# A change to a kernel

A Trainium2 kernel in raw Bass. Each change is traced through the code before it is run; then its result is given, and at the end why.

## The inputs

From the reference program:

~~~python
kernel_name = 'mk_gnn_ffn_d1_gnn_r8_9b7e7c'
~~~

The reference program's inputs, by name, type and shape:

~~~text
x: float32 [1250, 768]
src: int32 [21250]
dst: int32 [21250]
L0_gnn_W1: float32 [1024, 768]
L0_gnn_att_src1: float32 [8, 128]
L0_gnn_att_dst1: float32 [8, 128]
L0_gnn_b1: float32 [1024]
L0_gnn_W2: float32 [768, 1024]
L0_gnn_att_src2: float32 [1, 768]
L0_gnn_att_dst2: float32 [1, 768]
L0_gnn_b2: float32 [768]
L0_ffn_fc1_w: float32 [384, 768]
L0_ffn_fc1_b: float32 [384]
L0_ffn_fc2_w: float32 [768, 384]
L0_ffn_fc2_b: float32 [768]
L0_ffn_gate_pair: float32 [6, 2, 768]
L0_ffn_atom_in_w: float32 [5, 384, 768]
L0_ffn_atom_in_b: float32 [5, 384]
L0_ffn_atom_out_w: float32 [5, 768, 384]
L0_ffn_atom_out_b: float32 [5, 768]
L0_ffn_balance_bias: float32 [6, 2]
~~~

## The kernel

This version passes the check below. Parts that the changes do not touch are left out, as marked.

~~~python
from contextlib import ExitStack
import concourse.bass as bass
from concourse import mybir
F32 = mybir.dt.float32
F32R = mybir.dt.float32r
F16 = mybir.dt.float16
I32 = mybir.dt.int32
ACT = mybir.ActivationFunctionType
ALU = mybir.AluOpType
RMAX = bass.bass_isa.ReduceOp.max
N, D = 1250, 768
H, C = 8, 128
HC = H * C
FH = 384
NE = 21250
NP = 125
NT = N // NP
NG = NT // 2
GW = 2 * NP
# ... lines 20 to 32 stand in the diff
NCLS, NATOM = 6, 5
TOK = 32
QW = D // 4
UNIT0, PIECE = 256, 128
# ... lines 37 to 45 left out
PIECES = [0, 834, 1667, 2500]
# ... lines 47 to 49 left out
FUSED = NT - 2
# ... lines 51 to 53 left out
WH = HC + 2 * H
THIRDS = ((6, 0, 352), (7, 352, 704), (5, 704, WH))
HALVES = ((6, 0, 512), (7, 512, HC))
LAST_HALVES = ((4, 0, 512), (7, 512, HC))
LOGIT0 = HC - 704
# ... lines 59 to 71 left out
def ds(start, size):
    return bass.ds(start, size)
# ... lines 74 to 109 left out
def gnn_ffn_kernel(nc, x, src_cols, dst_cols, dst_rows, W1, W1T, as1T, ad1T, b1c, W2, W2T, as2T, ad2T,
                   b2, fc1T, fc1b, fc2T, fc2b, gate_pair, atom_inT, atom_inb, atom_outT, atom_outb,
                   balance, out):
    h1_d = nc.dram_tensor("h1_scratch", (N, HC), F32).ap()
    row_d = nc.dram_tensor("src_logit_rows", (H, 2, N), F32).ap()
    lc_d = nc.dram_tensor("log_count_scratch", (N, N), F32).ap()
    rden_d = nc.dram_tensor("reciprocal_scratch", (NT, H, NP), F32).ap()
    ctx = ExitStack()
    with ctx:
        def sb(name, shape, dt=F32, where=ctx):
            return where.enter_context(nc.sbuf_tensor(name, shape, dt))
        def sem(name):
            return ctx.enter_context(nc.semaphore(name))
        ident = sb("ident", [128, 128])
        zeros16 = sb("zeros16", [NP, 128], F16)
# ... lines 125 to 129 left out
        nad1 = sb("nad1", [NP, H, NT])
        nad2 = sb("nad2", [NP, NT])
        b1_sb = sb("b1_sb", [C, H])
        fc1b_sb = sb("fc1b_sb", [128, KF])
# ... lines 134 to 140 stand in the diff
        w_ctx = ExitStack()
        w2n_sb = sb("w2n_sb", [128, KD, HC], F32, w_ctx)
        w_ctx.close()
        w_ctx = ExitStack()
        atom_w = [sb(f"atom_w{i}", [128, KD * FH], F32, w_ctx) for i in range(2)]
        tok_ctx = ExitStack()
        gp = sb("gp", [NCLS, 2, D], F32, tok_ctx)
        tok_ctx.close()
        tok_ctx = ExitStack()
        bo = sb("bo", [NCLS, 2, D], F32, tok_ctx)
        tok_ctx.close()
        tok_ctx = ExitStack()
        cw = sb("cw", [NCLS, 2, D], F32, tok_ctx)
        tok_ctx.close()
        w_ctx.close()
        w_ctx = ExitStack()
        w2_sb = sb("w2_sb", [128, KC, D + 2], F32, w_ctx)
        w_ctx.close()
        w2_lo = sb("w2_lo", [128, KC, D + 2], F32R)
        two_ctx = ExitStack()
        h2_hi = sb("h2_hi", [NP, NT, D], F32R, two_ctx)
        x5 = sb("x5", [NP, D], F32, two_ctx)
        lo_ctx = ExitStack()
        h1Tt_lo = [sb(f"h1Tt_lo{p}", [C, H, NP], F32R, lo_ctx) for p in range(2)]
        rdT = [sb(f"rdT{p}", [C, H, NP], F32, lo_ctx) for p in range(2)]
        lo_ctx.close()
        atom_w.append(sb("atom_w2", [128, KD * FH], F32, two_ctx))
        whole = ExitStack()
        gT = sb("gT", [128, KF, GW], F32, whole)
        whole.close()
        gT_lo = sb("gT_lo", [128, KF, GW], F32R, two_ctx)
        tok_x = sb("tok_x", [NCLS, D], F32, two_ctx)
        tokT = sb("tokT", [128, KD, TOK], F32, two_ctx)
        two_ctx.close()
        early = ExitStack()
        pad0 = sb("pad0", [NP, 6 * N], F32, early)
        wrow1 = sb("wrow1", [2 * H, D], F32, early)
        srci = sb("srci", [CE, NCH], I32, early)
        dsti = sb("dsti", [CE, NCH], I32, early)
        srcf = sb("srcf", [CE, NCH], F32, early)
        dstf = sb("dstf", [CE, NCH], F32, early)
        qa = sb("qa", [CE, NCH], F32, early)
        qb = sb("qb", [CE, NCH], F32, early)
        qc = sb("qc", [CE, NCH], F32, early)
        dsr = sb("dsr", [NS, 2 * CE], I32, early)
        cmin = sb("cmin", [NS, 2], F32, early)
        cmax = sb("cmax", [NS, 2], F32, early)
        tlo = sb("tlo", [NS, NW], F32, early)
        cidx = sb("cidx", [NS, 2, 2], F32, early)
        a2 = sb("a2", [NS, 2, NW], F32, early)
# ... lines 191 to 225 stand in the diff
        whole = ExitStack()
        w1_sb = sb("w1_sb", [128, KD, WH], F32, whole)
        whole.close()
        w1_lo = sb("w1_lo", [128, KD, WH], F32R, p1)
        xn[1] = sb("xn1", [NP, D], F32, p1)
        xT_hi = [sb(f"xT_hi{p}", [128, KD, NP], F32R, p1) for p in range(2)]
        whole = ExitStack()
# ... lines 233 to 240 stand in the diff
        cols = [sb(f"cols{p}", [NP, 2 * H], F32, p1) for p in range(2)]
        p1.close()
        p3 = ExitStack()
        asb = [sb("asb0", [128, 2, N], F32, p3), None]
        L = [sb(f"L{r}", [NP, N], F32, p3) for r in range(RING)]
        PT_lo = [sb(f"PT_lo{p}", [NP, GW], F32R, p3) for p in range(2)]
# ... lines 247 to 255 left out
        once = ExitStack()
        rdA = [sb(f"rdA{p}", [C, H, NP], F32, once) for p in range(2)]
        once.close()
        asb[1] = sb("asb1", [128, 2, N], F32, p3)
        h1p_hi = [sb(f"h1p_hi{q}", [NP, 2, C], F32R, p3) for q in range(2)]
        h1p_lo = [sb(f"h1p_lo{q}", [NP, 2, C], F32R, p3) for q in range(2)]
        PT_hi = [sb(f"PT_hi{p}", [NP, 2, GW], F32R, p3) for p in range(2)]
        PT_diff = [sb(f"PT_diff{p}", [NP, GW], F32R, p3) for p in range(2)]
        pad3 = sb("pad3", [128, 476], F32, p3)
        PT = [sb(f"PT{s}", [NP, NT, GW], F32, p3) for s in range(2)]
        once = ExitStack()
        sb("pad_hT", [C, (H - 1) * N], F32, once)
        wrow2 = sb("wrow2", [2, HC], F32, once)
        once.close()
        hT = sb("hT", [C, H, N], F32, p3)
        p3.close()
        p4 = ExitStack()
        w2_ctx = ExitStack()
        w2_hi = sb("w2_hi", [128, KC, D + 2], F32R, w2_ctx)
        w2_ctx.close()
        x2 = [sb(f"x2_{j}", [NP, D], F32, p4) for j in range(2)]
        fc1_sb = sb("fc1_sb", [128, KD, FH], F32, p4)
        whole = ExitStack()
        fc2_sb = sb("fc2_sb", [128, KF, D], F32, whole)
        whole.close()
# ... lines 281 to 314 left out
        PT5_hi = sb("PT5_hi", [NP, NT, GW], F32R, p4)
        PT5_lo = sb("PT5_lo", [NP, NT, GW], F32R, p4)
# ... lines 317 to 319 left out
        gT_hi = sb("gT_hi", [128, KF, GW], F32R, p4)
        p4.close()
        bank = [ctx.enter_context(nc.psum_tensor(f"bank{b}", [128, 512], F32)) for b in range(8)]
# ... lines 323 to 333 left out
        logit_full, logit_rows, column_full, logit_done, h1_full, h1_out = (
            sem(n) for n in ("logit_full", "logit_rows", "column_full", "logit_done", "h1_full", "h1_out"))
        h1_stored = [sem(f"h1_stored{p}") for p in range(2)]
        rows_stored = sem("rows_stored")
# ... lines 338 to 346 stand in the diff
        nmr_ready, asb_first = sem("nmr_ready"), sem("asb_first")
        as1c_out, row1_full, row1_out = sem("as1c_out"), sem("row1_full"), sem("row1_out")
        head_first = sem("head_first")
# ... lines 350 to 384 left out
        def _(sp):
# ... lines 386 to 388 left out
            def store_lc(t):
                sp.wait_ge(lc_done, t + 1)
                flat = lc_d.rearrange("n m -> (n m)")[t * NP * N:(t + 1) * NP * N]
                for a, b in ROWS:
                    sp.dma_start(flat.rearrange("(w p r) -> p w r", w=SUB, p=NP)[a:b, :, :],
                                 LCw[t % 2][a:b, :].rearrange("p (w r) -> p w r", w=SUB)).then_inc(lc_stored[t % 2], 16)
# ... lines 395 to 430 left out
            def load_logits(q, h, b):
                c0, c1 = PIECES[b:b + 2]
                row = row_d[ds(h, 1), :, :].rearrange("a b n -> a (b n)")[:, c0:c1]
                sp.dma_start(asb[q][:, :, :].rearrange("p b n -> p (b n)")[:, c0:c1],
                             row.to_broadcast([128, c1 - c0])).then_inc(asb_in[q], 16)
# ... lines 436 to 531 left out
            sp.dma_start(b2_sb[:, :], b2.to_broadcast([128, D])).then_inc(bias_in, 16)
            sp.dma_start(fc2b_sb[:, :], fc2b.to_broadcast([128, D])).then_inc(bias_in, 16)
# ... lines 534 to 567 left out
            for a, b in ROWS:
                sp.dma_start(out[N - GW + a:N - GW + b, :], x2f[0][a:b, :]).then_inc(out_stored[0], 16)
            sp.wait_ge(out_done[1], NG)
            for a, b in ROWS:
                sp.dma_start(out[N - NP + a:N - NP + b, 0:HALF], x2f[1][a:b, 0:HALF]).then_inc(out_stored[1], 16)
            sp.wait_ge(out_done[1], NG + 1)
            sp.dma_start(out[N - NP:N - NP + CUT, HALF:D], x2f[1][0:CUT, HALF:D]).then_inc(out_stored[1], 16)
# ... lines 575 to 578 left out
        def _(pool):
            pool.memset(ident[:, :], 0.0).then_inc(consts_made, 1)
            pool.wait_ge(consts_made, 1)
            pool.affine_select(out=ident[:, :], in_=ident[:, :], compare_op=ALU.not_equal, fill=1.0,
# ... lines 583 to 595 stand in the diff
                          allow_small_or_imprecise_dtypes=True).then_inc(consts_made, 1)
            pool.memset(powers[:, 0:1], -0.5).then_inc(powers_set, 1)
            pool.memset(powers[:, 1:4], 0.5).then_inc(powers_set, 1)
            def scale_by_sums(t):
                p = t % 2
                pool.wait_ge(sq_ready, t)
                pool.tensor_scalar(var[p][:, :], mv[p][:, 1:2], 1.0 / D, LN_EPS, ALU.mult, ALU.add).then_inc(rstd_ready, 1)
                pool.wait_ge(rstd_ready, 2 * t)
                pool.tensor_tensor(rstd[:, t:t + 1], var[p][:, :], powers[:, 0:1], ALU.pow).then_inc(rstd_ready, 1)
                if t not in CENTRED:
                    pool.wait_ge(rstd_ready, 2 * t + 1)
                    pool.wait_ge(xn_ready, 1)
                    pool.tensor_scalar(nmr[p][:, :], stats[p][:, 0, 0:1], rstd[:, t:t + 1], None, ALU.mult
# ... lines 609 to 619 left out
            pool.dma_start(row_d[:, :, ROWN:N], rows1[:, :, ROWN:N]).then_inc(rows_stored, 16)
# ... lines 621 to 623 left out
            def add_bias(n):
                pool.wait_ge(x5_in, TWO * (n + 1))
                pool.tensor_tensor(x5[:, :], x5[:, :], b2_sb[0:NP, :], ALU.add).then_inc(xb_done, 1)
            def start_out(n):
# ... lines 628 to 630 left out
                pool.tensor_tensor(x2f[j][:, :], x2[j][:, :], fc2b_sb[0:NP, :], ALU.add).then_inc(x2f_done[j], 1)
# ... lines 632 to 675 left out
        def _(act):
# ... lines 677 to 681 left out
            for k in range(0, KD, 2):
                act.dma_start(w1_sb[:, k:k + 2, 0:HC], W1T.rearrange("(k p) n -> p k n", p=128)[:, k:k + 2, :]
# ... lines 684 to 691 left out
            def first_turned():
                act.wait_ge(xt_full, 1)
                act.copy(xT_first[:, 0:4, :], bank[3][:, 0:4 * NP].rearrange("p (k n) -> p k n", k=4))
                act.copy(xT_first[:, 4:6, :], bank[4][:, 0:2 * NP].rearrange("p (k n) -> p k n", k=2)
# ... lines 696 to 704 left out
                act.copy(xT_hi[p][:, 4:6, :], bank[4][:, 0:2 * NP].rearrange("p (k n) -> p k n", k=2)
                         ).then_inc(xT_ready, 1)
            def log_counts(t):
# ... lines 708 to 714 stand in the diff
            def features_out(t):
                act.wait_ge(h1_full, t + 1)
                freed(act, h1_stored[t % 2], TWO * (t // 2))
                pieces = THIRDS if t < FUSED else LAST_HALVES if t == NT - 1 else HALVES
# ... lines 719 to 725 left out
                for b, c0, c1 in pieces:
                    c1 = min(c1, HC)
                    c = act.activation(h1st[t % 2][:, c0:c1], bank[b][0:NP, 0:c1 - c0], ACT.Copy, scale=scale)
                    if c0 != pieces[-1][1]:
# ... lines 730 to 760 left out
            def store_h1(t):
                act.wait_ge(h1_out, t + 1)
                for a, b in ROWS:
                    act.dma_start(h1_d[t * NP + a:t * NP + b, :], h1st[t % 2][a:b, :]).then_inc(h1_stored[t % 2], 16)
# ... lines 765 to 770 left out
            for k in range(KD):
                act.wait_ge(w1_in[k // 2], 16)
                act.copy(w1_hi[:, k, 0:HC], w1_sb[:, k, 0:HC]).then_inc(w1_hi_done, 1)
# ... lines 774 to 819 left out
            def evac(hh, k, first=False, last=False):
# ... lines 821 to 824 left out
                for b in range(5):
# ... lines 826 to 829 left out
                    if b == PART // 2 and not (first and k - lag < NG):
# ... lines 831 to 833 left out
                        act.copy(PT[(k - lag) % 2][:, PART + 1, :], turned[0:NP, GW:2 * GW]).then_inc(tb_evac, 1)
                    else:
                        act.copy(PT[(k - lag) % 2][:, 2 * b:2 * b + 2, :],
                                 turned[0:NP, 0:2 * GW].rearrange("p (s n) -> p s n", s=2)).then_inc(tb_evac, 1)
# ... lines 838 to 851 left out
            def sums_out(hh, k, first=False, last=False):
# ... lines 853 to 861 left out
                act.copy(hT[:, ds(h, 1), g * GW:(g + 1) * GW].rearrange("c h n -> c (h n)"),
                         bank[2 + (k - lag) % 2][:, 0:GW]).then_inc(agg_out, 1)
# ... lines 864 to 897 left out
            def tile_of_hT(p, i):
# ... lines 899 to 901 left out
                act.copy(h1Tt_hi[p][:, :, :], hT[:, :, ds((2 * i + p) * NP, NP)]).then_inc(tile_ready, 1)
# ... lines 903 to 938 left out
            def evac_5(i, first=False):
                for b in range(5):
# ... lines 941 to 943 left out
                    act.copy(PT5_hi[:, 2 * b:2 * b + 2, :],
                             bank[T5BANK[i][b]][0:NP, 0:2 * GW].rearrange("p (s n) -> p s n", s=2)).then_inc(tb_evac, 1)
# ... lines 946 to 984 left out
            def units_out(part):
                for c in range(0, len(UNITS[part]), 4):
                    rows, at0 = TOK * min(4, len(UNITS[part]) - c), c // 4 * PIECE
                    last = act.copy(pre[0:rows, at0:at0 + PIECE], bank[7][0:rows, UNIT0 + at0:UNIT0 + at0 + PIECE])
                last.then_inc(pre_done, 1)
# ... lines 990 to 1039 left out
            act.dma_start(out[N - NP + CUT:N, HALF:D], x2f[1][CUT:NP, HALF:D]).then_inc(out_stored[1], 16)
        @block.tensor
        def _(pe):
            def keep_busy(count):
                for _ in range(count):
                    pe.transpose(bank[3][:, 0:128], ident[:, :], ident[:, :])
            def spans_turned():
# ... lines 1047 to 1068 stand in the diff
                for b in range(3):
                    pe.matmul(bank[b][0:NP, 0:CLOSE], zeros16[:, 0:NP],
# ... lines 1071 to 1086 stand in the diff
            def turn(t):
                pe.wait_ge(xn_ready, t + 1)
                freed(pe, xT_ready, t)
                freed(pe, rows_out, t - 2)
                for k in range(KD):
                    b, c = (3, k) if k < 4 else (4, k - 4)
                    mm = pe.transpose(bank[b][:, c * NP:(c + 1) * NP], xn[t % 2][:, k * 128:(k + 1) * 128],
                                      ident[0:NP, 0:NP])
# ... lines 1095 to 1104 left out
            def logit_columns(t):
                pe.wait_ge(logit_rows, NT - FUSED)
                alone(pe)
                c0 = COLUMN0 + 2 * H * (t - FUSED)
                pe.transpose(bank[5][0:NP, c0:c0 + 2 * H], tile_rows[t % 2][:, :], ident[0:2 * H, 0:2 * H]
                             ).then_inc(column_full, 1)
            def logit_turn(t):
# ... lines 1112 to 1116 left out
                pe.transpose(bank[4][0:H, TURNED:TURNED + NP], cols[t % 2][:, 0:H], ident[0:NP, 0:NP]
                             ).then_inc(rows_full, 1)
            def spread_last(j):
                pe.wait_ge(as1c_out, j + 1)
                pe.wait_ge(xT_ready, NT)
                if j == 0:
                    pe.wait_ge(h1_out, FUSED)
                    pe.transpose(bank[3][0:NP, NP:2 * NP], cols[ROWT % 2][:, 0:1].to_broadcast([NP, NP]), ident[0:NP, 0:NP])
# ... lines 1125 to 1128 left out
            def products(t, parts=(0, 1, 2), pieces=None, count=None):
                whole = pieces in (None, THIRDS[2:])
# ... lines 1131 to 1169 left out
            def first_products():
                pe.wait_ge(xT_ready, 1)
                for k in range(KD):
                    pe.wait_ge(w1_in[k // 2], 16)
                    for b, c0, c1 in THIRDS:
                        c1 = min(c1, HC)
# ... lines 1176 to 1253 left out
            def turn_reciprocals(hh, k, first=False, last=False):
# ... lines 1255 to 1263 left out
                pe.transpose(bank[4][0:t1 - t0, 0:NP], rden[q][:, t0:t1], ident[0:NP, 0:NP]).then_inc(rden_turned, 1)
# ... lines 1265 to 1534 left out
            def ffn_down_last():
                terms = ((gT_hi, fc2_hi, gelu_done, 2 * (NG - 1) + 1), (gT_hi, fc2_lo, None, 0),
                         (gT_lo, fc2_hi, gelu_lower, NG))
                for ms in ((0, 1), (2,)):
                    for b in range(2):
                        for part, (rows, weights, made, before) in enumerate(terms):
                            for m in ms:
                                if made is not None and b == 0:
                                    pe.wait_ge(made, before + m + 1)
# ... lines 1544 to 1589 left out
        def _(dve):
            def first_statistics():
# ... lines 1592 to 1595 left out
                dve.wait_ge(stat_step, 1)
                alone(dve)
                dve.bn_aggr(mv[0][:, :], stats[0][:, :, :]).then_inc(stat_step, 1)
# ... lines 1599 to 1605 stand in the diff
            dve.tensor_reduce(cmax[:, :], chunks, mybir.AxisListType.X, ALU.max).then_inc(span_step, 1)
            dve.wait_ge(span_step, 2)
            dve.wait_ge(consts_made, 7)
            for j in range(2):
                s = dve.tensor_scalar(a2[:, j, :], tlo[:, :], float(WD - 1), cmin[:, j:j + 1], ALU.add, ALU.is_ge)
            s.then_inc(span_step, 1)
            dve.wait_ge(span_step, 3)
            for j in range(2):
                s = dve.scalar_tensor_tensor(a3[:, j, :], tlo[:, :], cmax[:, j:j + 1], a2[:, j, :], ALU.is_le, ALU.mult)
            s.then_inc(span_step, 1)
            dve.wait_ge(span_step, 4)
            for e in range(2):
                s = dve.tensor_scalar(v0[:, e, :], a3[:, 0, :], cidx[:, e, 0:1], None, ALU.mult)
            s.then_inc(span_step, 1)
            dve.wait_ge(span_step, 5)
            for e in range(2):
                s = dve.scalar_tensor_tensor(vv[:, e * NW:(e + 1) * NW], a3[:, 1, :], cidx[:, e, 1:2], v0[:, e, :],
                                             ALU.mult, ALU.max)
# ... lines 1624 to 1651 stand in the diff
                ins.then_inc(plan_step, 1)
                dve.wait_ge(plan_step, planned[0])
            then(dve.tensor_scalar(flat(nf), first, 1.0, -1.0, ALU.max, ALU.mult))
            then(dve.tensor_reduce(st[:, :], nf[:, :, :], mybir.AxisListType.X, ALU.min))
            then(dve.tensor_tensor(off[0][:, :, :], nf[:, :, :], wide(st), ALU.subtract))
            then(dve.tensor_scalar(flat(off[1]), flat(off[0]), 15.0, None, ALU.min))
            then(dve.tensor_tensor(sw[:, :, :], off[1][:, :, :], wide(st), ALU.add))
            then(dve.tensor_tensor(flat(need[0]), last, flat(sw), ALU.subtract))
# ... lines 1660 to 1701 stand in the diff
            def mend(t):
                dve.wait_ge(ln_done, t + 1)
                v = LCw[t % 2][:, :]
                dve.scalar_tensor_tensor(v, v, 1e30, v, ALU.mult, ALU.min).then_inc(lc_done, 1)
            def first_column_out():
                dve.wait_ge(first_logits, 1)
                dve.wait_ge(rstd_ready, 1)
                dve.tensor_scalar(cols[0][:, 0:H], bank[5][0:NP, LOGIT0:LOGIT0 + H], rstd[:, 0:1], None, ALU.mult)
                dve.tensor_scalar(nad1[:, :, 0], bank[5][0:NP, LOGIT0 + H:LOGIT0 + 2 * H], rstd[:, 0:1], SLOPE - 1.0,
                                  ALU.mult, ALU.mult).then_inc(col_done, 1)
            def column_scaled(t):
                dve.wait_ge(h1_out, t + 1)
                dve.tensor_scalar(nad1[:, :, t], cols[t % 2][:, H:2 * H], SLOPE - 1.0, None, ALU.mult).then_inc(col_done, 1)
            def rows_of(t):
# ... lines 1716 to 1718 left out
                dve.tensor_scalar(rows1[:, 1, t * NP:(t + 1) * NP], turned, SLOPE, None, ALU.mult).then_inc(rows_out, 1)
# ... lines 1720 to 1724 left out
            def last_rows():
                dve.wait_ge(logit_rows, NT - FUSED)
                for t in range(FUSED, NT):
                    source = tile_rows[t - FUSED][0:H, :]
                    dve.tensor_copy(rows1[:, 0, t * NP:(t + 1) * NP], source)
                    dve.tensor_scalar(rows1[:, 1, t * NP:(t + 1) * NP], source, SLOPE, None, ALU.mult
# ... lines 1731 to 1736 left out
            def logit_columns_out(t):
                j = t - FUSED
                c0 = COLUMN0 + 2 * H * j
                dve.wait_ge(column_full, NT - FUSED)
                dve.tensor_copy(as1c[:, j:j + 1], bank[5][0:NP, c0:c0 + 1]).then_inc(as1c_out, 1)
                dve.tensor_scalar(nad1[:, :, t], bank[5][0:NP, c0 + H:c0 + 2 * H], SLOPE - 1.0, None, ALU.mult
                                  ).then_inc(logit_done, 1)
            def row_last(j):
                dve.wait_ge(row1_full, j + 1)
                spread_tiles = ((ROWT, NP), (FUSED, 0)) if j == 0 else ((NT - 1, 0),)
                for t, c0 in spread_tiles:
                    dve.tensor_copy(asb[0][0:NP, 0, t * NP:(t + 1) * NP], bank[3 + j][0:NP, c0:c0 + NP])
                    r = dve.tensor_scalar(asb[0][0:NP, 1, t * NP:(t + 1) * NP], bank[3 + j][0:NP, c0:c0 + NP], SLOPE, None,
                                          ALU.mult)
# ... lines 1751 to 1755 left out
                    r = dve.tensor_copy(wrow2[:, c * 256:(c + 1) * 256], bank[4][32 * c:32 * c + 2, 0:256])
                r.then_inc(watt_done, 1)
            def watt2_out():
                dve.wait_ge(wattp, 4)
# ... lines 1760 to 1766 stand in the diff
            ahead = one_hots(0, *plan_of(0))
            dve.wait_ge(attz_set, 1)
            dve.wait_ge(att1_in, 16 * 2)
            spread = attz[:, :, :].rearrange("c h m -> c (h m)")
# ... lines 1771 to 1774 left out
            for k in range(KD):
# ... lines 1776 to 1780 left out
                dve.tensor_tensor(w1_lo[:, k, 0:HC], w1_sb[:, k, 0:HC], w1_hi[:, k, 0:HC].bitcast(F32),
# ... lines 1782 to 1790 left out
            dve.tensor_copy(w1_hi[:, :, HC:WH], turned).then_inc(watt_done, 1)
            dve.wait_ge(watt_done, 2)
            dve.tensor_tensor(w1_lo[:, :, HC:WH], turned, w1_hi[:, :, HC:WH].bitcast(F32), ALU.subtract
# ... lines 1794 to 1837 left out
            def reciprocals(hh, k, first=False, last=False):
# ... lines 1839 to 1843 left out
                dve.tensor_scalar(dn[q][:, t0:t1], den[q][:, t0:t1], EPS, None, ALU.add).then_inc(dn_done, 1)
                dve.wait_ge(dn_done, m + 1)
                dve.reciprocal(rden[q][:, t0:t1], dn[q][:, t0:t1]).then_inc(rden_ready, 1)
            def logits(hh, k, first=False, last=False):
                if last:
                    return
                for tiles in blocks(k, first):
                    for s in tiles:
# ... lines 1852 to 1861 left out
                        dve.scalar_tensor_tensor(L[s % RING][:, :], asb[q][0:NP, 1, :],
                                                 nad1[:, ds(h, 1), t:t + 1].rearrange("p h t -> p (h t)"),
                                                 asb[q][0:NP, 0, :], ALU.add, ALU.max).then_inc(stt_done, 1)
# ... lines 1865 to 1909 left out
            def scale(p, i):
# ... lines 1911 to 1917 left out
                dve.tensor_tensor(part, part, by[p][:, :, :], ALU.mult).then_inc(scaled, 1)
# ... lines 1919 to 1933 left out
            def h2_out(p, i):
                t = 2 * i + p
                dve.wait_ge(h2a_done, t + 1)
                last = bank[2 * p + 1]
# ... lines 1938 to 1944 left out
            def row_of(source, count, start, width):
                dve.wait_ge(row_full, count)
                dve.tensor_copy(as2[:, ds(start, width)], source[0:NP, 0:width]).then_inc(row_out, 1)
# ... lines 1948 to 1979 left out
            def reciprocals_5(i):
                dve.wait_ge(exp_done, NG * H + 2 * i + 2)
                dve.tensor_scalar(dn5[:, :], den5[:, :], EPS, None, ALU.add).then_inc(dn_done, 1)
                dve.wait_ge(dn_done, BATCHES + i + 1)
                dve.reciprocal(rden5[:, :], dn5[:, :]).then_inc(rden_ready, 1)
            def mask_5(n):
# ... lines 1986 to 1995 left out
                dve.tensor_scalar(nm5[:, j:j + 1], mx5[:, j:j + 1], FLOOR, -1.0, ALU.max, ALU.mult).then_inc(nm_ready, 1)
            def norm_5(i, j, first=False):
# ... lines 1998 to 2016 left out
                dve.tensor_scalar(var5[j][:, :], mv5[j][:, 1:2], LN_EPS, None, ALU.add).then_inc(ln_step, 1)
# ... lines 2018 to 2020 left out
                dve.tensor_scalar(y5[j][:, :], x2[j][:, :], mv5[j][:, 0:1], rstd5[j][:, 0:1],
                                  ALU.subtract, ALU.mult).then_inc(y_ready, 1)
# ... lines 2023 to 2158 left out
def kernel(**inputs):
# ... lines 2160 to 2192 left out
    for name, value in fed.items():
        value = np.ascontiguousarray(value)
        arrays[f"in_{name}"] = value
        args.append(nc.dram_tensor(f"in_{name}", value.shape, mybir.dt.from_np(value.dtype), kind="ExternalInput").ap())
# ... lines 2197 to 2200 left out
~~~

## The check

Each version is built for the chip and then run in the instruction-level simulator with its race detector on. The run must end, and the outputs must be finite and agree with the reference within bounds. A version can fail by a data race, a semaphore race, a deadlock, NaN or inf, wrong values, a read of memory that it has not written, or a refusal by the build. The simulator fills memory that was never written with NaN and refuses most reads of bytes that still belong to an earlier tile.

## Change 1, to the kernel above

~~~diff
--- before.py
+++ after.py
@@ -20,13 +20,15 @@
 CE = 125
 NCH = NE // CE
 NS = NCH // 2
-SUB = 5
+SUB = 10
+HW = SUB // 2
 NW = NT * SUB
-WD = N // NW
-TRIP = 3
+WD = 13
+TRIP = 2
 VISIT = 2 * TRIP - 1
 NTRIP = (NCH + VISIT - 1) // VISIT
-COLS = 2 * NCH + 4
+SPAN = NCH + 2
+PAIRS = 2 * SPAN
 CLOSE = 16
 KD, KC, KF = D // 128, HC // 128, FH // 128
 HALF = D // 2
@@ -134,7 +136,7 @@
         tiny = sb("tiny", [NP, 1])
         powers = sb("powers", [NP, 4])
         as1c = sb("as1c", [NP, 2])
-        plan = sb("plan", [1, 2 * NT], I32)
+        plan = sb("plan", [1, 4 * NT], I32)
         w_ctx = ExitStack()
         w1n_sb = sb("w1n_sb", [C, H, D], F32, w_ctx)
         w_ctx.close()
@@ -191,35 +193,34 @@
         a3 = sb("a3", [NS, 2, NW], F32, early)
         v0 = sb("v0", [NS, 2, NW], F32, early)
         vv = sb("vv", [NS, 2 * NW], F32, early)
-        vm = sb("vm", [2 * NW, 1], F32, early)
-        sixteens = sb("sixteens", [1, SUB], F32, early)
-        nf = sb("nf", [1, NT, SUB], F32, early)
-        st = sb("st", [1, NT], F32, early)
-        off = [sb(f"off{i}", [1, NT, SUB], F32, early) for i in range(2)]
-        sw = sb("sw", [1, NT, SUB], F32, early)
-        need = [sb(f"need{i}", [1, NT, SUB], F32, early) for i in range(4)]
-        offw = sb("offw", [1, NT, SUB], F32, early)
+        vm = sb("vm", [NW, 2], F32, early)
+        sixteens = sb("sixteens", [1, HW], F32, early)
+        nf = sb("nf", [1, 2 * NT, HW], F32, early)
+        st = sb("st", [1, 2 * NT], F32, early)
+        off = [sb(f"off{i}", [1, 2 * NT, HW], F32, early) for i in range(2)]
+        sw = sb("sw", [1, 2 * NT, HW], F32, early)
+        need = [sb(f"need{i}", [1, 2 * NT, HW], F32, early) for i in range(4)]
+        offw = sb("offw", [1, 2 * NT, HW], F32, early)
         trip = sb("trip", [1, NT], F32, early)
-        trip2 = sb("trip2", [1, NT], F32, early)
+        trip2 = sb("trip2", [1, NT, 2], F32, early)
         run = [sb(f"run{i}", [1, 20], F32, early) for i in range(5)]
-        packed = sb("packed", [1, 2 * NT], F32, early)
+        packed = sb("packed", [1, 4 * NT], F32, early)
+        rcol = sb("rcol", [CE, 2, SPAN], F32, early)
         early.close()
         LC = sb("LC", [NP, NT, N])
         p1 = ExitStack()
         iota2 = sb("iota2", [CE, SUB * NP, 2], F16, p1)
-        gcol = sb("gcol", [CE, COLS], F32, p1)
-        r16 = sb("r16", [CE, COLS], F16, p1)
-        g16 = [sb(f"g16_{p}", [CE, COLS], F16, p1) for p in range(2)]
-        hotk = [sb(f"hotk{w}", [CE, TRIP, NP, 2], F16, p1) for w in range(SUB)]
-        hotr = [sb(f"hotr{w}", [CE, TRIP, GW, 2], F16, p1) for w in range(SUB)]
-        LCw = [sb("LCw0", [NP, SUB * GW], F32, p1)]
+        gcol = sb("gcol", [CE, 2, SPAN], F32, p1)
+        pad_hot = sb("pad_hot", [CE, 504], F32, p1)
+        hot = [sb(f"hot{w}", [CE, 2, TRIP, NP, 2], F16, p1) for w in range(SUB)]
+        LCw = [sb("LCw0", [NP, N], F32, p1)]
         xin = [sb("xin0", [NP, D], F32, p1)]
         stats = [sb(f"stats{p}", [NP, 2, 6], F32, p1) for p in range(2)]
         mv = [sb(f"mv{p}", [NP, 2], F32, p1) for p in range(2)]
         var = [sb(f"var{p}", [NP, 1], F32, p1) for p in range(2)]
         rstd = sb("rstd", [NP, NT], F32, p1)
         nmr = [sb(f"nmr{p}", [NP, 1], F32, p1) for p in range(2)]
-        LCw.append(sb("LCw1", [NP, SUB * GW], F32, p1))
+        LCw.append(sb("LCw1", [NP, N], F32, p1))
         xin.append(sb("xin1", [NP, D], F32, p1))
         xn = [sb("xn0", [NP, D], F32, p1), None]
         w1_hi = sb("w1_hi", [128, KD, WH], F32R, p1)
@@ -233,8 +234,13 @@
         xT = [sb(f"xT{p}", [128, KD, NP], F32, whole) for p in range(2)]
         whole.close()
         xT_lo = [sb(f"xT_lo{p}", [128, KD, NP], F32R, p1) for p in range(2)]
-        xT_first = sb("xT_first", [128, KD, NP], F32, p1)
-        h1st = [sb(f"h1st{p}", [NP, HC], F32, p1) for p in range(2)]
+        rg16 = sb("rg16", [CE, 2, PAIRS, 2], F16, p1)
+        pad_rg = sb("pad_rg", [CE, 56], F32, p1)
+        h1st = [sb("h1st0", [NP, HC], F32, p1)]
+        whole = ExitStack()
+        xT_first = sb("xT_first", [128, KD, NP], F32, whole)
+        whole.close()
+        h1st.append(sb("h1st1", [NP, HC], F32, p1))
         rows1 = sb("rows1", [H, 2, N], F32, p1)
         early_exp = sb("early_exp", [NP, 1], F32, p1)
         tile_rows = [sb(f"tile_rows{p}", [2 * H, NP], F32, p1) for p in range(2)]
@@ -338,9 +344,9 @@
         col_done, rows_full, rows_out = sem("col_done"), sem("rows_full"), sem("rows_out")
         span_step, span_turned, edge_step, plan_ready = (
             sem(n) for n in ("span_step", "span_turned", "edge_step", "plan_ready"))
-        plan_step, g16_set = sem("plan_step"), sem("g16_set")
-        hot_ready = [sem(f"hot_ready{w}") for w in range(SUB)]
-        hot_used = [sem(f"hot_used{w}") for w in range(SUB)]
+        plan_step, g16_set, pads_set = sem("plan_step"), sem("g16_set"), sem("pads_set")
+        hot_ready = [sem(f"hot_ready{v}") for v in range(HW)]
+        hot_used = [sem(f"hot_used{v}") for v in range(HW)]
         cnt_full, ln_done, lc_done = (sem(n) for n in ("cnt_full", "ln_done", "lc_done"))
         lc_in = [sem(f"lc_in{g}") for g in range(NG)]
         lc_stored = [sem(f"lc_stored{p}") for p in range(2)]
@@ -583,13 +589,14 @@
                                base=0, pattern=[[-1, 128]], channel_multiplier=1).then_inc(consts_made, 1)
             pool.memset(zeros16[:, :], 0.0).then_inc(consts_made, 1)
             pool.memset(tiny[:, :], 2.0 ** -60).then_inc(consts_made, 1)
-            pool.iota(tlo[:, :], pattern=[[WD, NW]], base=0, channel_multiplier=0,
+            pool.iota(tlo[:, :].rearrange("p (v e) -> p v e", e=2), pattern=[[2 * WD - 1, NW // 2], [WD - 1, 2]],
+                      base=0, channel_multiplier=0,
                       allow_small_or_imprecise_dtypes=True).then_inc(consts_made, 1)
             pool.iota(cidx[:, 0, :], pattern=[[-1, 2]], base=NCH, channel_multiplier=-2,
                       allow_small_or_imprecise_dtypes=True).then_inc(consts_made, 1)
             pool.iota(cidx[:, 1, :], pattern=[[1, 2]], base=1, channel_multiplier=2,
                       allow_small_or_imprecise_dtypes=True).then_inc(consts_made, 1)
-            for w in range(SUB):
+            for w in range(HW):
                 pool.memset(sixteens[:, w:w + 1], float(16 ** w)).then_inc(consts_made, 1)
             for j in range(2):
                 pool.iota(iota2[:, :, j], pattern=[[1, SUB * NP]], base=0, channel_multiplier=0,
@@ -708,7 +715,7 @@
                 act.wait_ge(cnt_full, t + 1)
                 freed(act, lc_stored[t % 2], TWO * (t // 2))
                 for b in range(3):
-                    c0, c1 = b * 2 * GW, min((b + 1) * 2 * GW, SUB * GW)
+                    c0, c1 = b * 2 * GW, min((b + 1) * 2 * GW, N)
                     last = act.activation(LCw[t % 2][:, c0:c1], bank[b][0:NP, 0:c1 - c0], ACT.Ln,
                                           bias=tiny[:, 0:1], scale=2.0)
                 last.then_inc(ln_done, 1)
@@ -1047,22 +1054,21 @@
                 pe.wait_ge(consts_made, 2)
                 keep_busy(26)
                 pe.wait_ge(span_step, 6)
-                pe.transpose(bank[2][0:2 * NW, 0:NS], vv[:, :], ident[0:NS, 0:NS]).then_inc(span_turned, 1)
+                for e in range(2):
+                    mm = pe.transpose(bank[2][0:NW, e * 128:e * 128 + NS], vv[:, e * NW:(e + 1) * NW], ident[0:NS, 0:NS])
+                mm.then_inc(span_turned, 1)
                 keep_busy(8)
                 pe.wait_ge(span_step, 7)
-                pe.transpose(bank[2][0:1, 128:128 + 2 * NW], vm[:, :], ident[0:2 * NW, 0:2 * NW]
-                             ).then_inc(span_turned, 1)
-            def end_of(hot, odd):
-                return hot[:, ds(2 * odd, 1), :, ds(odd, 1)].rearrange("p q n j -> p (q n j)")
+                for e in range(2):
+                    mm = pe.transpose(bank[2][0:1, (2 + e) * 128:(2 + e) * 128 + NW], vm[:, e:e + 1], ident[0:NW, 0:NW])
+                mm.then_inc(span_turned, 1)
             def count_plan(t):
-                aways = pe.value_load(plan[0:1, t:t + 1], min_val=0, max_val=(1 << 4 * SUB) - 1)
-                trips = pe.value_load(plan[0:1, NT + t:NT + t + 1], min_val=1, max_val=(NCH << 15) - 1)
-                start = (trips >> 15).with_bounds(min_val=0, max_val=NCH - 1)
+                trips = pe.value_load(plan[0:1, 2 * (NT + t):2 * (NT + t) + 1], min_val=1, max_val=(NCH << 16) - 1)
                 count = (trips & 63).with_bounds(min_val=1, max_val=NTRIP)
-                before = ((trips >> 6) & 511).with_bounds(min_val=0, max_val=NT * NTRIP)
-                return aways, start, count, before
+                before = ((trips >> 6) & 1023).with_bounds(min_val=0, max_val=NT * NTRIP)
+                return count, before
             def count_edges(t, plan_of_t):
-                aways, start, count, before = plan_of_t
+                count, before = plan_of_t
                 freed(pe, ln_done, t)
                 if t == NT - 1:
                     pe.wait_ge(ln_done, NT - 1)
@@ -1071,16 +1077,14 @@
                               iota2[:, :, :].rearrange("p r j -> p (r j)")[:, 0:CLOSE],
                               start=True, stop=False, skip_group_check=True)
                 with pe.Fori(0, count) as c:
-                    for w in range(SUB):
-                        out = bank[w // 2][0:NP, (w % 2) * GW:(w % 2 + 1) * GW]
-                        odd = ((start + (aways >> (4 * w)) + c) & 1).with_bounds(min_val=0, max_val=1)
-                        pe.wait_ge(hot_ready[w], before + c + 1)
-                        for q, j in ((0, 1), (1, 0), (1, 1), (2, 0)):
-                            pe.matmul(out, hotk[w][:, q, :, j], hotr[w][:, q, :, j], start=False, stop=True,
-                                      skip_group_check=True)
-                        mm = pe.matmul(out, end_of(hotk[w], odd), end_of(hotr[w], odd), start=False, stop=True,
-                                       skip_group_check=True)
-                        mm.then_inc(hot_used[w], 1)
+                    for v in range(HW):
+                        pe.wait_ge(hot_ready[v], before + c + 1)
+                        for w in (2 * v, 2 * v + 1):
+                            out = bank[w // 4][0:NP, (w % 4) * NP:(w % 4 + 1) * NP]
+                            for q, j in ((0, 0), (0, 1), (1, 0)):
+                                mm = pe.matmul(out, hot[w][:, 1, q, :, j], hot[w][:, 0, q, :, j], start=False, stop=True,
+                                               skip_group_check=True)
+                        mm.then_inc(hot_used[v], 1)
                 pe.matmul(bank[0][0:NP, 0:CLOSE], zeros16[:, 0:NP],
                           iota2[:, :, :].rearrange("p r j -> p (r j)")[:, 0:CLOSE],
                           start=False, stop=True, skip_group_check=True).then_inc(cnt_full, 1)
@@ -1599,7 +1603,17 @@
                 dve.wait_ge(stat_step, 2)
                 dve.tensor_scalar(nmr[0][:, :], mv[0][:, 0:1], -1.0, None, ALU.mult).then_inc(stat_step, 1)
                 dve.tensor_scalar(var[0][:, :], mv[0][:, 1:2], LN_EPS, None, ALU.add).then_inc(stat_step, 1)
+            def two_copies(v):
+                flat = v[:, :, :].rearrange("p c s -> p (c s)")
+                return flat[:, 1:1 + 2 * (SPAN - 1)].rearrange("p (c s) -> p c s", c=2)[:, :, 0:NCH]
+            def twice(v):
+                return v[:, :].unsqueeze(1).to_broadcast([CE, 2, NCH])
+            def pairs_of(kind):
+                return rg16[:, kind, :, :].rearrange("p (c i) j -> p c i j", c=2)[:, :, 0:SPAN // 2, :]
             dve.memset(attz[:, :, :], 0.0).then_inc(attz_set, 1)
+            dve.memset(gcol[:, :, :], -1.0).then_inc(pads_set, 1)
+            dve.memset(rcol[:, :, :], 0.0).then_inc(pads_set, 1)
+            dve.memset(rg16[:, :, :, :], -1.0).then_inc(pads_set, 1)
             dve.wait_ge(edges_in, 3 * TWO)
             chunks = dsr[:, :].rearrange("s (j e) -> s j e", j=2)
             dve.tensor_reduce(cmin[:, :], chunks, mybir.AxisListType.X, ALU.min).then_inc(span_step, 1)
@@ -1624,28 +1638,30 @@
             s.then_inc(span_step, 1)
             first_statistics()
             dve.wait_ge(span_turned, 1)
-            dve.tensor_reduce(vm[:, :], bank[2][0:2 * NW, 0:NS], mybir.AxisListType.X, ALU.max).then_inc(span_step, 1)
+            dve.tensor_reduce(vm[:, :], bank[2][0:NW, 0:2 * 128].rearrange("p (e s) -> p e s", e=2)[:, :, 0:NS],
+                              mybir.AxisListType.X, ALU.max).then_inc(span_step, 1)
             dve.tensor_copy(srcf[:, :], srci[:, :])
             dve.tensor_copy(dstf[:, :], dsti[:, :]).then_inc(edge_step, 1)
             dve.wait_ge(edge_step, 1)
-            dve.tensor_scalar(qa[:, :], srcf[:, :], 1.0 / GW, 0.5 / GW - 0.5, ALU.mult, ALU.add).then_inc(edge_step, 1)
+            dve.tensor_scalar(qa[:, :], srcf[:, :], 1.0 / NP, 0.5 / NP - 0.5, ALU.mult, ALU.add).then_inc(edge_step, 1)
             dve.wait_ge(edge_step, 2)
             dve.tensor_scalar(qb[:, :], qa[:, :], 1.5 * 2.0 ** 23, None, ALU.add).then_inc(edge_step, 1)
             dve.wait_ge(edge_step, 3)
             dve.tensor_scalar(qc[:, :], qb[:, :], -1.5 * 2.0 ** 23, None, ALU.add).then_inc(edge_step, 1)
-            dve.memset(gcol[:, NCH:COLS], -1.0)
-            dve.memset(r16[:, NCH:COLS], 0.0)
             for i in range(5):
                 dve.memset(run[i][:, :], 0.0).then_inc(hot_used[i], 1)
             dve.wait_ge(edge_step, 4)
-            dve.scalar_tensor_tensor(r16[:, 0:NCH], qc[:, :], -float(GW), srcf[:, :], ALU.mult, ALU.add
+            dve.wait_ge(pads_set, 3)
+            dve.scalar_tensor_tensor(two_copies(rcol), twice(qc), -float(NP), twice(srcf), ALU.mult, ALU.add
                                      ).then_inc(edge_step, 1)
-            dve.scalar_tensor_tensor(gcol[:, 0:NCH], dstf[:, :], float(SUB), qc[:, :], ALU.mult, ALU.add
+            dve.scalar_tensor_tensor(two_copies(gcol), twice(dstf), float(SUB), twice(qc), ALU.mult, ALU.add
                                      ).then_inc(edge_step, 1)
+            dve.wait_ge(edge_step, 5)
+            dve.tensor_copy(pairs_of(0), rcol[:, :, :].rearrange("p c (i j) -> p c i j", j=2)).then_inc(edge_step, 1)
             dve.wait_ge(span_turned, 2)
-            first, last = bank[2][0:1, 128:128 + NW], bank[2][0:1, 128 + NW:128 + 2 * NW]
+            first, last = bank[2][0:1, 256:256 + NW], bank[2][0:1, 384:384 + NW]
             flat = lambda v: v[:, :, :].rearrange("a t w -> a (t w)")
-            wide = lambda v: v[:, :].unsqueeze(2).to_broadcast([1, NT, SUB])
+            wide = lambda v: v[:, :].unsqueeze(2).to_broadcast([1, 2 * NT, HW])
             planned = [0]
             def then(ins):
                 planned[0] += 1
@@ -1660,42 +1676,47 @@
             then(dve.tensor_scalar(flat(need[1]), flat(need[0]), 1.0 / VISIT, (VISIT // 2 - NCH) / VISIT, ALU.mult, ALU.add))
             then(dve.tensor_scalar(flat(need[2]), flat(need[1]), 1.5 * 2.0 ** 23, None, ALU.add))
             then(dve.tensor_scalar(flat(need[3]), flat(need[2]), -1.5 * 2.0 ** 23, 1.0, ALU.add, ALU.max))
-            then(dve.tensor_reduce(run[0][:, 9:19], need[3][:, :, :], mybir.AxisListType.X, ALU.max))
+            then(dve.tensor_reduce(run[0][:, 9:19], flat(need[3]).rearrange("a (t w) -> a t w", t=NT), mybir.AxisListType.X, ALU.max))
             for i, shift in enumerate((1, 2, 4, 8)):
                 then(dve.tensor_tensor(run[i + 1][:, 8:18], run[i][:, 8:18], run[i][:, 8 - shift:18 - shift], ALU.add))
             then(dve.scalar_tensor_tensor(trip[:, :], run[4][:, 8:18], 64.0, run[0][:, 9:19], ALU.mult, ALU.add))
-            then(dve.scalar_tensor_tensor(trip2[:, :], st[:, :], 2.0 ** 15, trip[:, :], ALU.mult, ALU.add))
+            then(dve.scalar_tensor_tensor(trip2[:, :, :], st[:, :].rearrange("a (t e) -> a t e", e=2), 2.0 ** 16,
+                                          trip[:, :].unsqueeze(2).to_broadcast([1, NT, 2]), ALU.mult, ALU.add))
             dve.wait_ge(consts_made, 12)
             then(dve.tensor_tensor(offw[:, :, :], off[1][:, :, :],
-                                   sixteens[:, :].unsqueeze(1).to_broadcast([1, NT, SUB]), ALU.mult))
-            dve.tensor_scalar(packed[:, NT:2 * NT], trip2[:, :], NCH * 2.0 ** 15, None, ALU.add)
-            then(dve.tensor_reduce(packed[:, 0:NT], offw[:, :, :], mybir.AxisListType.X, ALU.add))
+                                   sixteens[:, :].unsqueeze(1).to_broadcast([1, 2 * NT, HW]), ALU.mult))
+            dve.tensor_scalar(packed[:, 2 * NT:4 * NT], flat(trip2), NCH * 2.0 ** 16, None, ALU.add)
+            then(dve.tensor_reduce(packed[:, 0:2 * NT], offw[:, :, :], mybir.AxisListType.X, ALU.add))
             dve.tensor_copy(plan[:, :], packed[:, :]).then_inc(plan_ready, 1)
             def local_rows(t):
-                dve.tensor_scalar(g16[t % 2][:, :], gcol[:, :], -float(t * SUB * NP), None, ALU.add).then_inc(g16_set, 1)
+                dve.tensor_scalar(pairs_of(1), gcol[:, :, :].rearrange("p c (i j) -> p c i j", j=2), -float(t * N), None,
+                                  ALU.add).then_inc(g16_set, 1)
             def plan_of(t):
-                aways = dve.value_load(plan[0:1, t:t + 1], min_val=0, max_val=(1 << 4 * SUB) - 1)
-                trips = dve.value_load(plan[0:1, NT + t:NT + t + 1], min_val=1, max_val=(NCH << 15) - 1)
+                aways = [dve.value_load(plan[0:1, 2 * t + e:2 * t + e + 1], min_val=0, max_val=(1 << 4 * HW) - 1)
+                         for e in range(2)]
+                trips = [dve.value_load(plan[0:1, 2 * (NT + t) + e:2 * (NT + t) + e + 1], min_val=1, max_val=(NCH << 16) - 1)
+                         for e in range(2)]
                 return aways, trips
             def one_hots(t, aways, trips):
-                start = (trips >> 15).with_bounds(min_val=0, max_val=NCH - 1)
-                count = (trips & 63).with_bounds(min_val=1, max_val=NTRIP)
-                before = ((trips >> 6) & 511).with_bounds(min_val=0, max_val=NT * NTRIP)
+                count = (trips[0] & 63).with_bounds(min_val=1, max_val=NTRIP)
+                before = ((trips[0] >> 6) & 1023).with_bounds(min_val=0, max_val=NT * NTRIP)
                 dve.wait_ge(g16_set, t + 1)
                 with dve.Fori(0, count) as c:
-                    for w in range(SUB):
-                        away = ((aways >> (4 * w)) & 15).with_bounds(min_val=0, max_val=15)
-                        pair = ((start + away + VISIT * c) >> 1).with_bounds(min_val=0, max_val=COLS // 2 - TRIP)
-                        dve.wait_ge(hot_used[w], before + c + 1)
-                        dve.tensor_tensor(hotr[w][:, :, :, :],
-                                          iota2[:, 0:GW, :].unsqueeze(1).to_broadcast([CE, TRIP, GW, 2]),
-                                          r16[:, ds(2 * pair, 2 * TRIP)].rearrange("p (q j) -> p q j", j=2)
-                                          .unsqueeze(2).to_broadcast([CE, TRIP, GW, 2]), ALU.is_equal)
-                        dve.tensor_tensor(hotk[w][:, :, :, :],
-                                          iota2[:, w * NP:(w + 1) * NP, :].unsqueeze(1).to_broadcast([CE, TRIP, NP, 2]),
-                                          g16[t % 2][:, ds(2 * pair, 2 * TRIP)].rearrange("p (q j) -> p q j", j=2)
-                                          .unsqueeze(2).to_broadcast([CE, TRIP, NP, 2]), ALU.is_equal
-                                          ).then_inc(hot_ready[w], 1)
+                    for v in range(HW):
+                        dve.wait_ge(hot_used[v], before + c + 1)
+                        for w in (2 * v, 2 * v + 1):
+                            start, away = trips[w // HW] >> 16, (aways[w // HW] >> (4 * (w % HW))) & 15
+                            after = start + away + VISIT * c + 1
+                            pair = ((after >> 1) + (after & 1) * SPAN).with_bounds(min_val=0, max_val=PAIRS - TRIP)
+                            dve.tensor_tensor(hot[w][:, 0, :, :, :],
+                                              iota2[:, 0:NP, :].unsqueeze(1).to_broadcast([CE, TRIP, NP, 2]),
+                                              rg16[:, 0, ds(pair, TRIP), :].unsqueeze(2).to_broadcast([CE, TRIP, NP, 2]),
+                                              ALU.is_equal)
+                            made = dve.tensor_tensor(hot[w][:, 1, :, :, :],
+                                                     iota2[:, w * NP:(w + 1) * NP, :].unsqueeze(1).to_broadcast([CE, TRIP, NP, 2]),
+                                                     rg16[:, 1, ds(pair, TRIP), :].unsqueeze(2).to_broadcast([CE, TRIP, NP, 2]),
+                                                     ALU.is_equal)
+                        made.then_inc(hot_ready[v], 1)
                 if t + 1 < NT:
                     local_rows(t + 1)
                     return plan_of(t + 1)
@@ -1760,7 +1781,7 @@
                 both = bank[4][:, 0:2 * KC].rearrange("p (k c) -> p k c", k=KC)
                 dve.tensor_copy(watt2[:, :, :], both).then_inc(watt_done, 1)
                 dve.tensor_copy(w2_sb[:, :, D:D + 2], both).then_inc(watt_done, 1)
-            dve.wait_ge(edge_step, 6)
+            dve.wait_ge(edge_step, 7)
             local_rows(0)
             dve.wait_ge(plan_ready, 1)
             dve.wait_ge(consts_made, 14)
~~~

### Trace

1. The diff, in order.
- Constants: SUB 5→10, HW=5, NW=100, WD=13, TRIP=2, VISIT=3, NTRIP=57, SPAN=172, PAIRS=344.
- `plan` grows from 20 to 40 int32.
- Early buffers: `vm` becomes [100,2], the planning tiles become [1,20,5], `trip2` [1,10,2], `packed` 40, and `rcol` is new.
- p1: `iota2` doubles, `gcol` is [125,2,172], ten `hot` tiles replace `hotk`/`hotr`, `rg16` replaces `r16`/`g16`, and `xT_first` now shares bytes with `h1st1`.
- Semaphores: `pads_set` is new; `hot_ready` and `hot_used` have HW entries.
- Pool: `tlo` iota and five `sixteens`.
- ScalarE: column limit N.
- TensorE: split transposes in bank 2, a shorter count plan, three matmuls per window in banks 0-2.
- VectorE: pads, two shifted copies, half-tile plans, one-hots, and `edge_step` 7.

2. Window geometry. `gcol = dst*10 + src//125` and `rcol = src - 125*(src//125)`, so 125*g+r = 1250*dst+src, the flat index. Window w of tile t holds local g in [125w,125w+125), which is 12.5 destinations. Pattern `[[25,50],[12,2]]` gives starts 0, 12, 25, 37, 50. Window 0 touches dst 0..12, window 1 touches 12..24, window 2 touches 25..37. The test `tlo+12 >= cmin` and `tlo <= cmax` covers each. The chunks match the windows.

3. Pool counts. ident takes 1-2, zeros16 3, tiny 4, tlo 5, cidx 6-7, five sixteens 8-12, iota2 13-14. The waits 7, 12 and 14 still name the right producers.

4. Span transposes. Outputs go to bank 2, partitions 0:100, columns 0:85 and 128:213; the reduce reads exactly [100,2,85]. The second pair writes columns 256:356 and 384:484, the ranges of `first` and `last`, within 512. The PE waits for `span_step` 7, so the reduce has finished. `keep_busy` uses bank 3. No unwritten PSUM is read.

5. Plan arithmetic. `first` carries 170-f, so nf=f-170; the need is round((span+1)/3): span 1, 2, 3 give 1, and span 4 gives 2, a ceiling. The maximum is 57, below 63; the prefix is at most 570, below 1023. `trip` is at most 570*64+57=36537, below 65536. Adding 170*65536 stays below 11.2 million, below 2^24, hence exact in fp32. `aways` is at most 16^5-1. `plan[2t+e]` and `plan[20+2t+e]` match `packed[0:20]` and `packed[20:40]`. An empty half gives nf=-1, start 169, need 1. This closes.

6. Do the shifted copies deliver consecutive chunks? `two_copies` takes flat 1..342, split as 2x171. Copy 0 puts chunk i at i+1; copy 1 puts it at flat 172+i. For k=0, after=1 and pair=0+172: chunks 0,1 then 2. For k=3, after=4 and pair=2 in copy 0: positions 4,5,6 are chunks 3,4,5. The matmuls use (0,0),(0,1),(1,0), so each trip of three counts each chunk once. At the last possible trip k=169+168=337, after=338, pair=169; k=336 gives 168+172=340. Both are under 342. Pairs 86..171 and 258..343 hold -1 in kind 1, so they contribute zero. Kind 0 pad matches are multiplied by those zeros.

7. First writes and fp16. `memset`s cover all of `gcol`, `rcol` and `rg16`; `wait_ge(pads_set, 3)` precedes the overwrites. `edge_step`: copies 1, qa 2, qb 3, qc 4, rcol 5, gcol 6, pair copy 7. The pair copy waits for 5, `local_rows(0)` for 7. `iota2` reaches 1249, exact in fp16; larger g values round no lower than 1250 and cannot match falsely.

8. Is single-buffered `rg16[:,1]` overwritten too soon? The last one-hot of tile t reads it, then `local_rows(t+1)` writes it with no wait between. Both are VectorE instructions. The Trainium skill's VectorE page calls the queue strict FIFO and says the next op does not start until the pipeline has emptied, while one not held may start earlier; its warning concerns reading what was just written. Here the earlier instruction only reads, and input consumption precedes the successor's stream. The following read is guarded by `wait_ge(g16_set, t + 1)`. The order is read before write, though this is the thinnest spot for the detector.

9. Hot tile handshake. The `run` memsets raise `hot_used[0..4]` to 1. For v=2 the windows are 4 and 5, using halves 0 and 1 through `w // HW`. VectorE signals after the fourth operation; the PE waits for `before+c+1`, issues six matmuls, and the last signals `hot_used[v]`. Matmuls complete in program order. At c=0 the threshold is before+1, and after count trips the value is before+count+1, the next tile's threshold. Both engines take the same count from the same low bits.

10. PSUM outputs. Windows 0-3 fill bank 0 columns 0:500, 4-7 bank 1, 8-9 bank 2 columns 0:250. The three opening matmuls clear the bits of each bank, and every window is visited at least once. `log_counts` reads 500, 500, 250 columns. LCw [125,1250] stored as (w=10, r=125) agrees with step 2.

11. Layout, assuming 32-byte rounding. Old before `LCw0`: 2528+1376+2112+7520+15040=28576. New: 5024+1376+2016+20160=28576, equal. Early bytes come to about 48.5 KB, inside `LC`'s 50000, and `rcol` is dead before the counts exist. `rg16`+pad is 2976 against 3008 for the old `xT_first`, so later p1 buffers sit 32 bytes lower relative to LC. Whether a later-phase tensor touches that edge rests on lines left out. Total growth is negligible.

12. `xT_first` under `h1st1`. Its writer is `first_turned`; `h1st1` is first written by `features_out(1)`, after `h1_full` reaches 2. The PE's first-tile products precede that in program order, so those reads are over. Any reader other than the PE is in lines left out.

13. Operands. The one-hot operands are [125,2,125,2], three free dimensions, all starting at partition 0; the fp16 slices are unit step innermost. The stationary operand has 125 columns. All are legal.

14. Weighing. The index arithmetic, counts and bounds all close. The riskiest new access is the rewrite of `rg16[:,1]` in `local_rows(t+1)`, closed by in-order VectorE execution with `wait_ge(g16_set, t + 1)` behind it; the moved p1 buffers are a smaller residual risk. The forecast is a pass.

Verdict before the run: it passes the check (chance of passing: 73 in 100).

### Result

The version failed with a data race.

~~~text
RaceCondition: Single-core race (core 0)
WRITE(rg16) without proper synchronization with prior op READ(rg16) which is DVE instruction #56, but this WRITE is only synchronized with DVE instructions through #54.
Prior Instruction I-6609 : DVE TensorTensor out=[dt.float16@hot0_set+500:[[1000, 125], [1, 500]]] in=[dt.float16@iota2_set:[[2500, 125], [0, 2], [1, 250]], dt.float16@rg16_set:R[DVE_tmp_6614][[1376, 125], [2, 2], [0, 125], [1, 2]]] op=AluOpType.is_equal 
Current Instruction I-6912 : DVE TensorScalarPtr out=[dt.float16@rg16_set+688:[[1376, 125], [344, 2], [1, 172]]] in=[dt.float32@gcol_set:[[344, 125], [1, 344]], -1250] op0=AluOpType.add reverse0=False op1=AluOpType.bypass reverse1=False apply_transpose=False is_tensor_scalar_addr=False is_scalar_tensor_tensor=False is_tensor_tensor_scan=False negate_second_output=False  update:S[g16_set]++1
~~~

## Trying a fix

The WRITE is `local_rows(1)`: its constant -1250 is -(t * N) at t = 1. The READ, DVE instruction #56, is window 0's second `tensor_tensor` of `one_hots(0, ...)`, since it writes `hot0_set+500`. Nothing between them waits for that read; the WRITE is ordered only through #54, likely `local_rows(0)`, by `wait_ge(g16_set, t + 1)`. Step 8 took queue order as enough. The change replaced the alternating `g16[t % 2]` with the single `rg16[:, 1]`, so the next tile overwrites what this tile reads. With the single `rg16[:, 1]` kept, a repair must order the tile's last read before `local_rows(t + 1)`. The last window pair's final one-hot raises `hot_ready[HW - 1]` to `before + count`; VectorE waiting for that covers all earlier ones. A second buffer would move the p1 layout.

~~~diff
--- before.py
+++ after.py
@@ -1719,4 +1719,5 @@
                         made.then_inc(hot_ready[v], 1)
                 if t + 1 < NT:
+                    dve.wait_ge(hot_ready[HW - 1], before + count)
                     local_rows(t + 1)
                     return plan_of(t + 1)
~~~

The loop adds one to `hot_ready[HW - 1]` in each of `count` trips, and earlier tiles added `before`, so the new wait needs precisely the final increment and cannot block on TensorE. Later increments follow the wait on VectorE. No bytes move. The remaining risks are the runtime sum used outside the loop, resembling `before + c + 1`, and faults hidden so far, above all `xT_first` sharing bytes with `h1st1`, whose other readers are left out. Chance of passing: 82 in 100.

The patched version passed the check.

The run confirms that the wait on `hot_ready[HW - 1]` removes the reported race and that no further fault shows in the check; the patched version was not run on a chip. The patch cures the fault. "A second buffer would move the p1 layout" is false: `pad_hot` holds 2016 bytes, enough for the 1376 of a second kind 1.

## Why change 1 failed

By the race detector's message, a VectorE write after a VectorE read of the same bytes needs proper synchronization, which queue order alone did not give here. Before the change, `local_rows(t + 1)` rewrote the buffer of tile t-1, whose reads tile t's `hot_used[w]` waits covered.

Chip harm is unclear: the Trainium skill's PSUM page calls VectorE's queue strict FIFO, while its VectorE page describes a drain, lets an instruction not held start earlier, and measures stale reads after writes.

The trace in hindsight. Step 8 went wrong. It found the exact pair, "`local_rows(t+1)` writes it with no wait between", and then closed it on in-order VectorE execution. It cited the warning that an instruction not held may start earlier, yet assumed that input consumption precedes the next stream. It called the pair "the thinnest spot for the detector" but did not ask what the detector accepts. It also credited "strict FIFO" to the VectorE page; those words come from the PSUM and TensorE pages. The wait `dve.wait_ge(g16_set, t + 1)` orders the later read after the write; it does nothing for the earlier read.

The printed code pointed the other way. The changed code has a wait between two VectorE writes of the same bytes: `dve.wait_ge(pads_set, 3)` stands between the pad memset and the overwrite.

Step 9 held the needed arithmetic: `before+count+1` is first awaited by the next tile, after `local_rows` has been issued. The patched version waits for `before + count` on the last pair's `hot_ready` ahead of that call. Step 14 repeated the false closure. The plan arithmetic of step 5, the pair bounds of step 6 and the p1 byte sums of step 11 recount correctly.

To carry over. To carry over, before a compute instruction rewrites a buffer, above all where a change has replaced an alternating buffer with a single one, find or add a semaphore wait or an explicit drain that covers every earlier compute or DMA read of the old contents, even when the reads and the rewrite are all on VectorE. FIFO issue on VectorE does not by itself satisfy this race detector.
